# A change to a kernel

A Trainium2 kernel in raw Bass. Each change is traced through the code before it is run; then its result is given, and at the end why.

## The inputs

The reference program's inputs, by name, type and shape:

~~~text
x: float32 [4, 512, 512]
fside_BxSx1_0: float32 [4, 512, 1]
cond_2048: float32 [4, 512]
L1_cond_ada_w: float32 [512, 3072]
L1_cond_ada_b: float32 [3072]
L1_cond_qkv_w: float32 [512, 6144]
L1_cond_qkv_b: float32 [6144]
L1_cond_out_w: float32 [2048, 512]
L1_cond_out_b: float32 [512]
L1_cond_ffn_w1: float32 [512, 2048]
L1_cond_ffn_b1: float32 [2048]
L1_cond_ffn_w2: float32 [2048, 512]
L1_cond_ffn_b2: float32 [512]
~~~

## The kernel

This version passes the check below. Parts that the changes do not touch are left out, as marked.

~~~python
from contextlib import ExitStack
import numpy as np
import concourse.bass as bass
from concourse import mybir
F32 = mybir.dt.float32
F32R = mybir.dt.float32r
I32 = mybir.dt.int32
U16 = mybir.dt.uint16
BF16 = mybir.dt.bfloat16
F16 = mybir.dt.float16
ALU = mybir.AluOpType
ACT = mybir.ActivationFunctionType
AX = mybir.AxisListType
P = 128
B, T, D = 4, 512, 512
H, DH = 16, 128
F = 2048
# ... lines 18 to 20 left out
C = D // P
NT = T // P
KC = F // P
HALF = 1024
QUAD = 4
NHALF = 48
# ... lines 27 to 34 left out
ROWS = (slice(0, T // 2), slice(T // 2, T))
Y_PIECES = C + 1
LNS = 3
BANKS = {"out": (7, 4, 5, 6, 7), "mlp_out": (4, 5, 6, 7), "mlp_in": (4, 5, 6, 7, 0, 1, 2, 4, 5, 0, 1, 6, 7, 2, 0, 1)}
def mlp_in_users(bank, before=KC):
    return 1 + max((f for f in range(before) if BANKS["mlp_in"][f] == bank), default=-1)
# ... lines 41 to 47 left out
for _name, _n in (("bq", H), ("bk", H), ("bv", H), ("ob", C), ("b1", KC), ("b2", C),
                  ("ada_b", 6 * C), ("s", B * NT), ("cond", C * B)):
# ... lines 50 to 52 left out
def bisection_slots():
    places = [("out", u, r) for u in range(1, 4) for r in range(4)][2:-4]
    places += [("mlp_in", u, r) for u in range(4) for r in range(4) if (u or r == 3) and (u < 3 or r)]
    places += [("mlp_out", u, r) for u in range(4) for r in range(4)]
    del places[LEVEL - HEAD_STEPS]
    return {place: HEAD_STEPS + n for n, place in enumerate(places[:STEPS - HEAD_STEPS])}
SLOTS = bisection_slots()
# ... lines 60 to 65 stand in the diff
FAR = float(1 << 20)
UNIT = float(2.0 ** -(LEVEL + 1))
HOLD = 7
def places():
    place = {}
# ... lines 71 to 75 left out
    for unit in range(NUNIT):
        for j in range(2):
            place[unit_half(unit, j)] = (unit % 2, j)
# ... lines 79 to 87 left out
def unit_half(unit, j):
    return 22 + j if unit == 0 else NQKV + 2 * unit + j
def rows_half(n):
    at = n - unit_half(8, 0)
# ... lines 92 to 101 left out
PRE = tuple([v_half(1, 0), v_half(1, 1)] + [unit_half(u, j) for u in (6, 7, 8, 9) for j in range(2)])
EARLY = 4
ORDER = [n for n in range(EARLY)] + list(PRE) + [n for n in range(EARLY, NHALF) if n not in PRE]
AT = {n: k for k, n in enumerate(ORDER)}
AHEAD = EARLY + len(PRE)
# ... lines 107 to 110 left out
def mlp_place(n):
    return ("mlp_in", n // 4, n % 4) if n < KC else ("mlp_out", 0, n - KC)
# ... lines 113 to 118 left out
def is_first(b):
    return isinstance(b, int) and b == 0
def block_kernel(nc, x, cond, weights, ada_w, cols, out):
    ctx = ExitStack()
    with ctx:
# ... lines 124 to 159 left out
        gate_row = at("gate_row", [P, 2, D], F32, v_at)
        z = at("z", [P, NT, D], F32, v_at + 8192)
        x2 = at("x2", [P, NT, D], F32, v_at + 16384)
# ... lines 163 to 173 left out
        before = new("before", [P, P], F16)
        ada = new("ada", [P, 6 * C, B], F32)
        ada1 = new("ada1", [P, 2 * C], F32)
        ada2 = new("ada2", [P, 4 * C], F32)
# ... lines 178 to 209 left out
        gate_rows = nc.dram_tensor("gate_rows", (B * 2 * C, P), F32, kind="Internal").ap()
        by_rows = weights[unit_half(8, 0):unit_half(8, 0) + 8].rearrange("(u j) p n -> j p u n", j=2)
        bank = [ctx.enter_context(nc.psum_tensor(f"bank{i}", [P, 512], F32)) for i in range(8)]
# ... lines 213 to 232 left out
        zt_done, xt_full, xt_hi, xt_lo = sem("zt_done"), sem("xt_full"), sem("xt_hi"), sem("xt_lo")
        xt_lo0, xm_first = sem("xt_lo0"), sem("xm_first")
        f_done, g_done, h_hi, h_lo = sem("f_done"), sem("g_done"), sem("h_hi"), sem("h_lo")
        gates_turned, gates_copied = sem("gates_turned"), sem("gates_copied")
        y2_half, y2_tile, gated_ready, rows_saved, row_in = (sem("y2_half"), sem("y2_tile"), sem("gated_ready"),
# ... lines 238 to 247 left out
        y_added, y2_added = sem("y_added"), sem("y2_added")
        out_stored = sem("out_stored")
        waits_met = sem("waits_met")
        STORE_CREDIT = 16
# ... lines 252 to 256 left out
        def wait_apart(eng, signal, value):
            eng.wait_ge(signal, value)
            eng.sem_inc(waits_met, 1)
        desk_saved = [sem(f"desk_saved{i}") for i in range(DESKS)]
        def desk(k):
            turn = (k - EARLY) % DESKS
# ... lines 263 to 272 left out
        def w_wait(eng, b, n):
            if is_first(b) and n in PRE:
                eng.wait_ge(w_in[PLACE[n]], 16 * (w_credit(PLACE[n]) + before_in_place(n, PRE) + 1))
            elif is_first(b):
                eng.wait_ge(w_ready, AT[n] + 1)
            else:
                eng.wait_ge(w_in[PLACE[n]], b * (16 * USES[PLACE[n]]) + 16 * (TURN[n] + 1))
        @block.sync
        def _(sp):
            def save_split(k):
                n = ORDER[k]
                sp.wait_ge(w_ready, k + 1)
                if n in PRE:
# ... lines 286 to 292 stand in the diff
                    by = rows_half(ORDER[k])
                    if by is None:
                        sp.dma_start(wraw[:, k % 2, :], weights[ORDER[k]]).then_inc(raw_in[k % 2], 16)
                    else:
# ... lines 297 to 303 stand in the diff
                sp.wait_ge(w_saved[PLACE[n]], 16 * before_in_place(n, ORDER[:EARLY] + ORDER[AHEAD:]))
                sp.dma_start(w_place(n), scratch[n]).then_inc(w_in[PLACE[n]], 16)
            def load_split(b, n, freed, count):
                wait_apart(sp, freed, count)
                sp.dma_start(w_place(n), scratch[n]).then_inc(w_in[PLACE[n]], 16)
# ... lines 309 to 314 left out
            def load_qk(b, h):
                if h >= 2:
                    load_split(b, qk_half(h), k_done, b * H + (h - 1))
                else:
                    load_split(b, qk_half(h), y2_tile, b * OUT_TILES)
            def load_unit_half(b, u, half):
                n = unit_half(u, half)
                if u == 0:
                    load_split(b, n, v_done, b * H + H)
                elif u == 1:
                    load_split(b, n, k_done, b * H + (H - 1 + half))
                elif u in (2, 3) and half == 0:
                    load_split(b, n, pv_done, b * H + (H - 1 + u - 2))
                elif u < 6:
                    load_split(b, n, y_done, b * Y_PIECES + (u - 1 if u < 5 else Y_PIECES))
                elif u < 10:
                    load_split(b, n, f_done, b * KC + 4 * (u - 5))
# ... lines 332 to 336 left out
            def load_x(b):
                sp.dma_start(rank, seq(x_seq, b)).then_inc(xn_in, 16)
                row = cond[b:b + 1, :] if isinstance(b, int) else cond[bass.ds(b, 1), :]
                sp.dma_start(tb[:, :], row.to_broadcast([P, T])).then_inc(tb_in, 16)
            def load_x_again(b):
                sp.dma_start(xr[:, :, :].rearrange("p i d -> p (i d)"), seq(x_seq, b)).then_inc(xr_in, 16)
            def store(b):
# ... lines 344 to 352 stand in the diff
                sp.dma_start(gate_rows, gate_t[:, :]).then_inc(rows_saved, 16)
            def load_gate_row(b):
                wait_apart(sp, y_added, b + 1)
                rows = gate_rows.rearrange("(b k) p -> b (k p)", b=B)
                sp.dma_start(gate_row[:, :, :].rearrange("p k d -> p (k d)"), rows[b:b + 1].to_broadcast([P, 2 * D]))\
                    .then_inc(row_in, 16)
            def first_sequence():
                load_raw(2, AHEAD + 2)
                for k in range(EARLY):
                    save_split(k)
                wait_apart(sp, xm_ready, 1)
                load_x(1)
                save_gate_rows()
                for i in range(DESKS):
                    sp.wait_ge(desk_saved[i], 16 * len(range(i, len(PRE), DESKS)))
                for n in PRE:
                    if n in (v_half(1, 0), v_half(1, 1)):
                        load_ahead(n, v_done, QUAD)
                load_raw(AHEAD + 2, AT[unit_half(3, 0)])
                wait_apart(sp, pt_done, H * NT)
                load_x_again(1)
# ... lines 374 to 380 stand in the diff
                load_gate_row(0)
                load_raw(AT[unit_half(10, 0)] + 2, NHALF)
                save_split(NHALF - 2)
                save_split(NHALF - 1)
                for place in PLACES:
                    sp.wait_ge(w_saved[place], 16 * w_credit(place))
            def sequence(b, last=False):
# ... lines 388 to 391 left out
                if not last:
                    wait_apart(sp, xm_ready, b + 1)
# ... lines 394 to 403 left out
                if not last:
                    wait_apart(sp, pt_done, b * (H * NT) + H * NT)
# ... lines 406 to 414 left out
            sp.sem_inc(out_stored, STORE_CREDIT)
            for place in PLACES:
                sp.sem_inc(w_in[place], 16 * w_credit(place))
            for i in range(NT):
                sp.dma_start(rank[:, i * T:(i + 1) * T], x_seq[0][:, i * T:(i + 1) * T]).then_inc(x0_in[i], 16)
            sp.wait_ge(x0_in[NT - 1], 16)
            load_raw(0, 2)
            for c in range(C):
                sp.dma_start(adaw[:, c, :], ada_w[c * P:(c + 1) * P, :]).then_inc(ada_in, 16)
            load_x_again(0)
            first_sequence()
# ... lines 426 to 434 stand in the diff
            nc.gpsimd.memset(ident[:, :], 0.0).then_inc(ident_zero, 1)
            nc.gpsimd.memset(ones[:, :], 1.0).then_inc(ident_zero, 1)
            nc.gpsimd.memset(minus_half[:, :], -0.5).then_inc(consts_ready, 1)
            nc.gpsimd.memset(big[:, :], BIG).then_inc(consts_ready, 1)
            nc.gpsimd.memset(minus_half_big[:, :], -BIG / 2).then_inc(consts_ready, 1)
# ... lines 440 to 454 left out
            def split_lo(k):
                region, half = PLACE[ORDER[k]]
                span = slice(half * HALF, (half + 1) * HALF)
# ... lines 458 to 461 left out
            def split_early(k):
                region, half = PLACE[ORDER[k]]
# ... lines 464 to 467 left out
            def first_rows_lo(b):
                for c in range(C):
                    pool.wait_ge(xt_full, (b * LNS + 2) * C + (c + 1))
                    pool.wait_ge(xt_hi, (b * LNS + 2) * C + (c + 1))
                    nc.gpsimd.tensor_tensor(xT[:, 1, c, ROWS[0]], tmp[:, c, ROWS[0]],
                                            xT[:, 0, c, ROWS[0]].bitcast(F32), ALU.subtract).then_inc(xt_lo0, 1)
            def scale_low():
                nc.gpsimd.tensor_scalar(low[:, :], keys16[:, :, 0], UNIT, None, ALU.mult).then_inc(low_scaled, 1)
            def split_on_desk(k):
                if k == HOLD:
                    wait_apart(pool, cand_ready, LEVEL + 1)
                turn = (k - EARLY) // DESKS
                if turn:
                    pool.wait_ge(desk_saved[(k - EARLY) % DESKS], 16 * turn)
# ... lines 482 to 486 left out
            def finish_modulation():
# ... lines 488 to 490 left out
                nc.gpsimd.tensor_tensor(ada[:, :, :], ada[:, :, :],
                                        ada_b.unsqueeze(2).to_broadcast([P, 6 * C, B]), ALU.add)
                pool.drain()
                for part in (1, 4):
                    nc.gpsimd.tensor_scalar(ada[:, part * C:(part + 1) * C, :], ada[:, part * C:(part + 1) * C, :],
                                            1.0, None, ALU.add)
                pool.drain()
                nc.gpsimd.tensor_copy(ada1[:, :], ada[:, 0:2 * C, 0]).then_inc(ada_ready, 1)
# ... lines 499 to 501 left out
                nc.gpsimd.tensor_tensor(gates[:, :, 1, :], gate2, b2.unsqueeze(1).to_broadcast([P, B, C]), ALU.mult)\
                    .then_inc(gated_ready, 1)
            def first_sequence():
                for k in range(AHEAD, NHALF):
                    if ORDER[k] == qk_half(4):
# ... lines 507 to 512 stand in the diff
            scale_low()
            for k in range(EARLY):
                split_early(k)
            for k in range(EARLY, AHEAD):
                split_on_desk(k)
            finish_modulation()
            first_sequence()
            for b in range(1, B):
                if b < B - 1:
                    clear_diagonal(b + 1, *range(NT))
                first_rows_lo(b)
        @block.scalar
        def _(act_e):
# ... lines 526 to 544 left out
                nc.scalar.mul(far_cand[:, :], cand[:, :], -FAR / unit(t, LEVEL)).then_inc(far_ready, 1)
                act_e.wait_ge(far_ready, t * 2 + 1)
                act_e.wait_ge(ties_counted, t + 1)
                nc.scalar.activation(low[:, :], low[:, :], ACT.Identity, bias=far_cand[:, :], scale=FAR / unit(t, LEVEL))\
                    .then_inc(far_ready, 1)
            def ln_root(k, lo=0, hi=NT):
# ... lines 551 to 558 stand in the diff
                    nc.scalar.activation(tmp[:, c, rows], bank[c][:, rows], ACT.Identity,
                                         bias=shift[:, c:c + 1], scale=scale1[:, c:c + 1]).then_inc(xt_full, 1)
            def split_hi(b, n, freed, count):
                if not is_first(b) or AT[n] < AHEAD:
                    return
                region, half = PLACE[n]
                act_e.wait_ge(freed, count)
                k = AT[n]
                if TURN[n]:
                    act_e.wait_ge(w_saved[PLACE[n]], 16 * before_in_place(n, ORDER[:EARLY] + ORDER[AHEAD:]))
# ... lines 569 to 577 left out
            def split_qk(b, h):
                if h >= 2:
                    split_hi(b, qk_half(h), k_done, b * H + (h - 1))
                else:
                    split_hi(b, qk_half(h), y2_tile, b * OUT_TILES)
            def split_unit(b, u, *halves_of_it):
                for half in halves_of_it or (0, 1):
                    n = unit_half(u, half)
                    if u == 0:
                        split_hi(b, n, v_done, b * H + H)
                    elif u == 1:
                        split_hi(b, n, k_done, b * H + H)
                    elif u < 6:
                        split_hi(b, n, y_done, b * Y_PIECES + (u - 1 if u < 5 else Y_PIECES))
                    elif u < 10:
                        split_hi(b, n, f_done, b * KC + 4 * (u - 5))
                    else:
                        split_hi(b, n, y2_half, b * OUT_HALVES + (2 * (u - 10) + half + 1))
            def v_part(b, idx):
                act_e.wait_ge(v_done, b * H + (idx + 1))
                if b and idx == 0:
                    act_e.wait_ge(y2_added, b * OUT_TILES)
                if idx == QUAD:
                    act_e.wait_ge(out_stored, b * 16 + STORE_CREDIT)
                bk = bank[4 + idx] if idx < 4 else bank[7]
                nc.scalar.copy(v[:, (idx // 4) % 2, 0, idx % 4, :], bk[:, :]).then_inc(v_hi, 1)
            def qk_part(b, h):
# ... lines 605 to 609 left out
                nc.scalar.activation(qk[:, 1, 0, :], bank[5 if h else 2][:, :], ACT.Identity,
                                     bias=col("bk", h))\
# ... lines 612 to 639 left out
            def refill(b, h, half):
                if h in (3, 7):
                    split_v(b, h // QUAD + 2, half)
                elif h == 11:
                    split_unit(b, 0, half)
            def sequence(b, last=False):
# ... lines 646 to 664 left out
                next_count(("out", 1, 3))
                split_unit(b, 2, 1)
                for r in range(4):
                    if r % 2 == 0:
                        split_unit(b, 3, r // 2)
# ... lines 670 to 678 stand in the diff
                    next_count(mlp_place(n))
                    f = n - GELU_LAG
                    if f < 0:
                        continue
                    act_e.wait_ge(f_done, b * KC + (f + 1))
                    if f >= 4:
                        act_e.wait_ge(h_lo, b * KC + (f - 3))
                    bk = bank[BANKS["mlp_in"][f]]
                    nc.scalar.activation(tmp[:, f % 4, :], bk[:, :], ACT.Gelu,
                                         bias=col("b1", f)).then_inc(g_done, 1)
                    nc.scalar.activation(act[:, 0, f, :], bk[:, :], ACT.Gelu,
# ... lines 690 to 692 left out
                    elif f % 4 == 1 and f > 4:
                        split_unit(b, 5 + f // 4, 1)
                for u in range(4):
                    for r in range(4):
# ... lines 697 to 700 left out
                        if 4 * u + r >= GELU_LAG:
                            next_count(("mlp_out", u, r))
                        if (u, r) == (0, 2):
                            split_unit(b, 10, 0)
                        elif (u, r) == (1, 2):
                            split_unit(b, 11, 0)
                        elif (u, r) == (2, 0):
                            split_unit(b, 11, 1)
                            if not last:
                                ln_root(b * LNS + LNS + 1)
                        elif not last and (u, r) in ((2, 3), (3, 1)):
                            split_v(b + 1, 0, u - 2)
                if not last:
                    ln_hi(b * LNS + LNS + 1, ada1[:, 0:C], ada1[:, C:2 * C])
# ... lines 715 to 723 left out
            act_e.wait_ge(ada_done, 1)
            nc.scalar.copy(ada[:, :, :].rearrange("p m b -> p (m b)"), bank[0][:, 0:6 * C * B]).then_inc(ada_raw, 1)
            ln_root(0, 0, NT // 2)
            act_e.wait_ge(ada_ready, 1)
            act_e.wait_ge(gates_turned, 1)
# ... lines 729 to 736 stand in the diff
                sequence(b)
            sequence(B - 1, last=True)
        @block.vector
        def _(dve):
            V = nc.vector
            def count(t, step):
                end = count_split(t)
                src = keys16[:, :end, 1] if step < LEVEL else low[:, :end]
                with nc.allow_low_precision(reason=EXACT):
                    V.tensor_scalar(passed_v[:, :end], src, cand[:, :], None, op0=ALU.is_ge, op1=ALU.add,
                                    accum_out=cnt_v[:, :]).then_inc(counted_v, 1)
                if is_t0(t):
                    far = TOP_BIT / (1 << step % LEVEL) / 2 * unit(t, step)
                    V.tensor_scalar(bounds[:, 0:1], cand[:, :], -far, None, ALU.add)
                    V.tensor_scalar(bounds[:, 1:2], cand[:, :], far, None, ALU.add)
# ... lines 752 to 756 left out
            def topk_rowmax(t):
# ... lines 758 to 765 left out
                src = small[:, COLS["s"][0]:COLS["s"][1]].rearrange("p (b i) -> p b i", b=B)
                V.tensor_scalar(scur[:, :], src[:, t, :], float(np.float32(T ** -0.5)), None, ALU.mult)
            def topk_adj(t, lo, hi):
                dve.wait_ge(xexp_done, t * NT + hi)
                V.reciprocal(rinv[:, lo:hi], nxsum[:, lo:hi])
                dve.drain()
                V.tensor_tensor(factor[:, lo:hi], rinv[:, lo:hi], scur[:, lo:hi], ALU.mult)
                dve.drain()
                dve.wait_ge(tb_in, t * 16 + 16)
                for i in range(lo, hi):
                    V.scalar_tensor_tensor(adj[:, i, :], tb[:, :], factor[:, i:i + 1], adj[:, i, :],
                                           ALU.mult, ALU.mult).then_inc(adj_ready, 1)
                dve.drain()
            def topk_keys(t, lo, hi):
                for i in range(lo, hi):
# ... lines 781 to 790 left out
            def topk_move(t, step):
# ... lines 792 to 796 left out
                else:
                    V.tensor_scalar(step_up[:, :], total(step)[:, 0:1], float(KTOP - P * NCOUNT // 2) - 0.5, bit,
                                    ALU.is_gt, ALU.mult)
                    dve.drain()
                    move = V.tensor_scalar(cand[:, :], cand[:, :], step_up[:, :], -bit / 2, ALU.add, ALU.add)
# ... lines 802 to 841 left out
            def normalise(k, src, parts, lo=0, hi=NT):
                take_moments(lo, hi, parts)
                scale_rows(k, src, lo, hi)
            def take_moments(lo, hi, parts):
                dve.drain()
                for i in range(lo, hi):
                    ins = V.bn_aggr(meanvar[:, i, :], stats[:, i, 0:parts, :].rearrange("p a s -> p (a s)"))
                ins.then_inc(var_ready, 1)
                dve.drain()
                for i in range(lo, hi):
                    V.tensor_scalar(var[:, i:i + 1], meanvar[:, i, 1:2], EPS, None, ALU.add)
                dve.drain()
            def scale_rows(k, src, lo, hi):
                dve.wait_ge(std_ready, k + 1)
                V.reciprocal(rstd[:, lo:hi], std[:, lo:hi])
                dve.drain()
                V.tensor_tensor(newt[:, lo:hi], rstd[:, lo:hi], rstd[:, lo:hi], ALU.mult)
                dve.drain()
                V.scalar_tensor_tensor(newt[:, lo:hi], newt[:, lo:hi], -0.5, var[:, lo:hi], ALU.mult, ALU.mult)
                dve.drain()
                V.scalar_tensor_tensor(rstd[:, lo:hi], newt[:, lo:hi], 1.5, rstd[:, lo:hi], ALU.add, ALU.mult)
                dve.drain()
                for i in range(lo, hi):
                    V.tensor_scalar(z[:, i, :], src[:, i, :], meanvar[:, i, 0:1], rstd[:, i:i + 1],
                                    ALU.subtract, ALU.mult).then_inc(z_ready, 1)
            def modulate_lo(k, rows=slice(0, T), done=xt_lo):
                for c in range(C):
                    dve.wait_ge(xt_full, k * C + (c + 1))
                    dve.wait_ge(xt_hi, k * C + (c + 1))
                    V.tensor_tensor(xT[:, 1, c, rows], tmp[:, c, rows], xT[:, 0, c, rows].bitcast(F32),
                                    ALU.subtract).then_inc(done, 1)
            def v_part(b, idx):
                dve.wait_ge(v_hi, b * H + (idx + 1))
                bk = bank[4 + idx] if idx < 4 else bank[7]
# ... lines 876 to 879 left out
            def qk_part(b, h):
# ... lines 881 to 883 left out
                biased_lo(qk[:, 1, 1, :], bank[5 if h else 2][:, :], col("bk", h), qk[:, 1, 0, :]).then_inc(k_lo, 1)
            def topk_under_head(t, h):
                if h == 0:
                    topk_rowmax(t)
                elif h == 1:
                    topk_adj(t, 0, 2)
                elif h == 2:
                    topk_adj(t, 2, NT)
                    topk_keys(t, 0, 1)
                elif h == 3:
                    topk_keys(t, 1, 3)
                elif h == 4:
                    topk_keys(t, 3, NT)
                    start_level(t, 0)
                elif h >= FIRST_TOTAL:
                    count(t, h + 1 - FIRST_TOTAL)
            def head(b, h, last):
                tile = h * NT
                for i in range(NT + 1):
# ... lines 903 to 909 left out
                    if i < NT:
                        V.tensor_scalar(nbias[:, i:i + 1], rowmax[:, i:i + 1], -SCALE, None, ALU.mult)\
                            .then_inc(nbias_ready, 1)
                    if i:
                        V.tensor_scalar(prob[:, i - 1, :], prob[:, i - 1, :], rinv[:, i - 1:i], None, ALU.mult)\
# ... lines 915 to 929 left out
            def gate(gated, u, bias, gates, bk, rows=slice(0, T)):
                V.tensor_scalar(yT[:, u, rows], bk[:, rows], col(bias, u), gates[:, u:u + 1],
                                ALU.add, ALU.mult).then_inc(gated, 1)
            def hidden_lo(b, f):
                dve.wait_ge(h_hi, b * KC + (f + 1))
                V.tensor_tensor(act[:, 1, f, :], tmp[:, f % 4, :], act[:, 0, f, :].bitcast(F32),
                                ALU.subtract).then_inc(h_lo, 1)
            def sequence(b, last=False):
                src = ada[:, 2 * C:6 * C, b] if isinstance(b, int) else \
                    ada[:, 2 * C:6 * C, bass.ds(b, 1)].rearrange("p c a -> p (c a)")
                V.tensor_copy(ada2[:, :], src)
# ... lines 941 to 945 left out
                    head(b, h, last)
                def step_at(place):
                    if not last and place in SLOTS:
                        topk_step(b + 1, SLOTS[place])
                def attn_gate(u, half=0):
# ... lines 951 to 962 stand in the diff
                        V.tensor_tensor(x2[:, i, :], x2[:, i, :], gate_row[:, 1, :], ALU.add)
                    dve.drain()
                def add_back(u, base, bk, lo=0, hi=NT):
                    part = slice(u * P, (u + 1) * P)
                    return V.tensor_tensor(x2[:, lo:hi, part], base[:, lo:hi, part],
                                           bank[bk][:, 0:(hi - lo) * P].rearrange("p (i j) -> p i j", i=hi - lo),
                                           ALU.add)
# ... lines 970 to 985 left out
                attn_add(3, 0)
                dve.drain()
                row_stats(x2, 0, 0, D, range(0, NT // 2))
                normalise(b * LNS + 2, x2, 1, 0, NT // 2)
                attn_gate(3, 1)
# ... lines 991 to 998 stand in the diff
                                x2[:, :, :].rearrange("p i d -> p (i d)"),
                                xm[:, :, :].rearrange("p i d -> p (i d)"), ALU.add)
                dve.drain()
                for n in range(KC + LOW_LAG):
                    step_at(mlp_place(n))
                    if n >= LOW_LAG:
                        hidden_lo(b, n - LOW_LAG)
                for u in range(4):
                    for r in range(4):
                        if 4 * u + r >= LOW_LAG:
                            step_at(("mlp_out", u, r))
                        if not last and ("mlp_out", u, r) == RANK_SLOT:
                            next_modulation(b + 1)
                            topk_mask(b + 1)
                            row_stats(xm, 0, 0, D)
                            normalise(b * LNS + LNS + 1, xm, 1)
                add_gated_bias()
                for t in range(OUT_TILES - 1):
# ... lines 1017 to 1023 stand in the diff
                V.tensor_copy(ada1[:, :], src)
            topk_rowmax(0)
            topk_adj(0, 0, 2)
            topk_adj(0, 2, NT)
            topk_keys(0, 0, NT)
            start_level(0, 0)
# ... lines 1030 to 1032 left out
            row_stats(xm, 0, 0, D, range(0, NT // 2))
            take_moments(0, NT // 2, 1)
            masked_rows(NT // 2, NT).then_inc(xm_ready, 1)
            scale_rows(0, xm, 0, NT // 2)
            row_stats(xm, 0, 0, D, range(NT // 2, NT))
            normalise(1, xm, 1, NT // 2, NT)
            modulate_lo(0, ROWS[0])
            modulate_lo(1, ROWS[1])
# ... lines 1041 to 1043 left out
            for b in range(1, B - 1):
                sequence(b)
            sequence(B - 1, last=True)
        @block.tensor
        def _(pe):
            def mm3(dst, w_hi_ap, w_lo_ap, x_hi_ap, x_lo_ap, first, last):
                pe.matmul(dst, w_hi_ap, x_hi_ap, start=first, stop=False)
                pe.matmul(dst, w_hi_ap, x_lo_ap, start=False, stop=False)
                return pe.matmul(dst, w_lo_ap, x_hi_ap, start=False, stop=last)
# ... lines 1053 to 1070 left out
            def transpose_z(k, tiles=range(NT), chunks=range(C)):
                for i in tiles:
                    pe.wait_ge(z_ready, k * NT + (i + 1))
                    for c in chunks:
                        ins = pe.transpose(bank[c][:, i * P:(i + 1) * P], z[:, i, c * P:(c + 1) * P], ident[:, :])
                        if i == tiles[-1]:
                            ins.then_inc(zt_done, 1)
            def v_mm(bk, m, c):
                part, rows = slice(c * T, (c + 1) * T), slice(m * P, (m + 1) * P)
                return mm3(bk[:, :], xT[:, 0, c, rows], xT[:, 1, c, rows], w[:, 0, 0, part], w[:, 0, 1, part],
                           c == 0, c == C - 1)
            def first_v_tiles(b):
                for c in range(C):
                    if c % 2 == 0:
                        w_wait(pe, b, v_half(0, c // 2))
                    part = slice(c * T, (c + 1) * T)
                    pe.wait_ge(xt_hi, (b * LNS + 1) * C + (c + 1))
# ... lines 1088 to 1092 left out
                    for m in range(NT - 1):
                        ins = pe.matmul(bank[4 + m][:, :], xT[:, 1, c, m * P:(m + 1) * P], w[:, 0, 0, part],
                                        start=False, stop=c == C - 1)
                        if c == C - 1:
                            ins.then_inc(v_done, 1)
            def v_tiles_by_rows():
                for c in range(C):
                    if c % 2 == 0:
                        w_wait(pe, 0, v_half(0, c // 2))
                    part = slice(c * T, (c + 1) * T)
                    pe.wait_ge(xt_hi, c + 1)
                    for m in range(NT // 2):
                        x_hi = xT[:, 0, c, m * P:(m + 1) * P]
                        pe.matmul(bank[4 + m][:, :], x_hi, w[:, 0, 0, part], start=c == 0, stop=False)
                        pe.matmul(bank[4 + m][:, :], x_hi, w[:, 0, 1, part], start=False, stop=False)
                transpose_z(0, range(NT // 2, NT))
                for c in range(C):
                    part = slice(c * T, (c + 1) * T)
                    pe.wait_ge(xt_lo, c + 1)
                    for m in range(NT // 2):
                        ins = pe.matmul(bank[4 + m][:, :], xT[:, 1, c, m * P:(m + 1) * P], w[:, 0, 0, part],
                                        start=False, stop=c == C - 1)
                        if c == C - 1:
                            ins.then_inc(v_done, 1)
                for c in range(C):
                    pe.wait_ge(xt_hi, C + c + 1)
                    pe.wait_ge(xt_lo, C + c + 1)
                    ins = v_mm(bank[6], NT // 2, c)
                ins.then_inc(v_done, 1)
            def v_tile(b, idx):
# ... lines 1123 to 1125 left out
                for c in range(C):
                    if m == 0 and c % 2 == 0:
                        w_wait(pe, b, v_half(q, c // 2))
                    ins = v_mm(bank[7], m, c)
                ins.then_inc(v_done, 1)
            def qk_proj(b, h):
                w_wait(pe, b, qk_half(h))
                for which, done in ((0, q_done), (1, k_done)):
                    bk = bank[(4 if h else 1) + which]
                    if h == 1:
                        pe.wait_ge(v_lo, b * H + (which + 1))
                    for c in range(C):
                        part = slice((h % 2) * HALF + c * 2 * P + which * P, (h % 2) * HALF + c * 2 * P + which * P + P)
                        ins = mm3(bk[:, :], w[:, 1, 0, part], w[:, 1, 1, part], xT[:, 0, c, :], xT[:, 1, c, :],
                                  c == 0, c == C - 1)
                    ins.then_inc(done, 1)
            def head(b, h, last):
                pe.wait_ge(q_lo, b * H + (h + 1))
                pe.wait_ge(k_lo, b * H + (h + 1))
                for i in range(NT):
                    rows = slice(i * P, (i + 1) * P)
                    mm3(bank[i][:, :], qk[:, 0, 0, rows], qk[:, 0, 1, rows], qk[:, 1, 0, :], qk[:, 1, 1, :],
# ... lines 1148 to 1154 left out
                if h == H - 1:
                    wide(b, "out", 0, 9, KC - 1, y_done)
                    wide(b, "out", 1, 0, 6, y_done)
                pe.wait_ge(prob_ready, b * (H * NT) + (h * NT + NT))
                for j in range(NT):
                    for i in range(NT):
                        ins = pe.transpose(bank[j][:, i * P:(i + 1) * P], prob[:, i, j * P:(j + 1) * P], ident[:, :])
                    ins.then_inc(pt_done, 1)
                if h + QUAD < H:
                    v_tile(b, h + QUAD)
                elif h < H - 1:
# ... lines 1166 to 1174 left out
                for j in range(NT):
                    pe.wait_ge(pt_lo, b * (H * NT) + (h * NT + j + 1))
                    part = slice(m * P, (m + 1) * P)
                    ins = mm3(bank[6][:, :], v[:, q % 2, 0, j, part], v[:, q % 2, 1, j, part],
                              probT[:, 0, j, :], probT[:, 1, j, :], j == 0, j == NT - 1)
                ins.then_inc(pv_done, 1)
            def transpose_back(b, u, gated, back, tiles=range(NT), half=0):
                pe.wait_ge(gated, b * Y_PIECES + (u + 1 + half))
                for i in tiles:
                    bk, at = (BACK_LAST, i - NT // 2) if half else (u, i)
                    ins = pe.transpose(bank[bk][:, at * P:(at + 1) * P], yT[:, u, i * P:(i + 1) * P], ident[:, :])
                ins.then_inc(back, 1)
            def wide(b, phase, u, lo, hi, done, rows=slice(0, T), half=0):
                for kc in range(lo, hi):
                    if kc % 8 == 0:
                        w_wait(pe, b, unit_half(u, kc // 8))
                    if kc >= KC - 2:
                        pe.wait_ge(o_lo, b * H + (kc + 2))
                    part = slice(kc * P, (kc + 1) * P)
                    ins = mm3(bank[BANKS[phase][u + half]][:, rows], w[:, u % 2, 0, part], w[:, u % 2, 1, part],
                              act[:, 0, kc, rows], act[:, 1, kc, rows], kc == 0, kc == KC - 1)
# ... lines 1196 to 1207 stand in the diff
                    for t in range(OUT_TILES):
                        if kc == 0:
                            pe.wait_ge(h_hi, b * KC + mlp_in_users(BANKS["mlp_out"][t]))
                        out_mm(t, kc)
                        ins = out_mm(t, kc + 1)
                        if t == OUT_TILES - 1:
                            ins.then_inc(y2_half, 1)
                        if t % 2:
                            between(b, ("mlp_out", kc // 4, kc % 4 + t // 2), last)
                for half in range(2):
# ... lines 1218 to 1226 stand in the diff
                    return
                if place in SLOTS:
                    take_total(b + 1, SLOTS[place])
                if place == RANK_SLOT:
                    take_ranks(b + 1)
                if place == LN1_SLOT:
                    transpose_z(b * 2 + 2)
            def mlp_in(b, last):
                def mm_hi(f, c, rows):
                    part = slice(c * T + f * P, c * T + (f + 1) * P)
                    pe.matmul(bank[4 + f][:, rows], w[:, 0, 0, part], xT[:, 0, c, rows], start=c == 0, stop=False)
                    pe.matmul(bank[4 + f][:, rows], w[:, 0, 1, part], xT[:, 0, c, rows], start=False, stop=False)
                def mm_lo(f, c, rows):
                    part = slice(c * T + f * P, c * T + (f + 1) * P)
                    return pe.matmul(bank[4 + f][:, rows], w[:, 0, 0, part], xT[:, 1, c, rows], start=False,
                                     stop=c == C - 1)
                def mm(f, c, rows=slice(0, T)):
                    unit = 4 + f // 4
                    part = slice(c * T + (f % 4) * P, c * T + (f % 4 + 1) * P)
                    return mm3(bank[BANKS["mlp_in"][f]][:, rows], w[:, unit % 2, 0, part], w[:, unit % 2, 1, part],
                               xT[:, 0, c, rows], xT[:, 1, c, rows], c == 0, c == C - 1)
                for half in range(2):
                    for c in range(C):
                        if c % 2 == 0:
                            w_wait(pe, b, unit_half(4, c // 2))
                        if not half and c == C - 1:
                            transpose_z(b * 2 + 1, range(NT // 2, NT), range(C - 1))
                        pe.wait_ge(xt_hi, (b * LNS + 2 + half) * C + (c + 1))
                        for f in range(4):
                            if not half and c == 0 and BANKS["mlp_in"][f] == BACK_LAST:
                                pe.wait_ge(y_added, b + 1)
                            mm_hi(f, c, ROWS[half])
                        if not half and c == C - 1:
                            transpose_z(b * 2 + 1, range(NT // 2, NT), range(C - 1, C))
                        if half:
                            pe.wait_ge(xt_lo, (2 * b + 2) * C + (c + 1))
                        else:
                            pe.wait_ge(xt_lo0, b * C + (c + 1))
                        for f in range(4):
                            ins = mm_lo(f, c, ROWS[half])
                            if half and c == C - 1:
                                ins.then_inc(f_done, 1)
                between(b, ("mlp_in", 0, 3), last)
                for f in range(4, KC):
                    if mlp_in_users(BANKS["mlp_in"][f], f):
                        pe.wait_ge(h_hi, b * KC + mlp_in_users(BANKS["mlp_in"][f], f))
                    for c in range(C):
                        if f % 4 == 0 and c % 2 == 0:
                            w_wait(pe, b, unit_half(4 + f // 4, c // 2))
                        ins = mm(f, c)
                    ins.then_inc(f_done, 1)
                    between(b, ("mlp_in", f // 4, f % 4), last)
            def sequence(b, first=False, last=False):
                if first:
                    v_tiles_by_rows()
                else:
                    pe.wait_ge(y2_added, b * OUT_TILES - 1)
                    first_v_tiles(b)
                qk_proj(b, 0)
                if not first:
                    pe.wait_ge(y2_added, b * OUT_TILES)
# ... lines 1288 to 1291 left out
                wide(b, "out", 0, KC - 1, KC, y_done)
                between(b, ("out", 1, 2), last)
                wide(b, "out", 1, 10, KC, y_done)
# ... lines 1295 to 1300 left out
                wide(b, "out", 3, 0, KC, y_done, ROWS[0])
                transpose_back(b, 2, y_gated, y_back)
                wide(b, "out", 3, 0, 2, y_done, ROWS[1], 1)
                transpose_back(b, 3, y_gated, y_back, range(0, NT // 2))
                wide(b, "out", 3, 2, KC, y_done, ROWS[1], 1)
# ... lines 1306 to 1308 left out
                mlp_out(b, last)
            pe.wait_ge(consts_ready, CONSTS)
            c0 = COLS["cond"][0]
            for step in range(STEPS):
# ... lines 1313 to 1316 left out
                if step >= ADA_STEP:
                    m = step - ADA_STEP
                    for c in range(C):
                        ins = pe.matmul(bank[0][:, m * B:(m + 1) * B], adaw[:, c, m * P:(m + 1) * P],
                                        small[:, c0 + c * B:c0 + (c + 1) * B], start=c == 0, stop=c == C - 1)
            ins.then_inc(ada_done, 1)
# ... lines 1323 to 1355 left out
def kernel(x, fside_BxSx1_0, cond_2048, L1_cond_ada_w, L1_cond_ada_b, L1_cond_qkv_w, L1_cond_qkv_b,
# ... lines 1357 to 1363 left out
    def columns(a):
# ... lines 1365 to 1378 left out
~~~

## The check

Each version is built for the chip and then run in the instruction-level simulator with its race detector on. The run must end, and the outputs must be finite and agree with the reference within bounds. A version can fail by a data race, a semaphore race, a deadlock, NaN or inf, wrong values, a read of memory that it has not written, or a refusal by the build. The simulator fills memory that was never written with NaN and refuses most reads of bytes that still belong to an earlier tile.

## Change 1, to the kernel above

~~~diff
--- before.py
+++ after.py
@@ -60,6 +60,7 @@
 OUT_TILES = NT
 BACK_LAST = 7
 OUT_HALVES = 6
+COLUMN_HALVES = (slice(0, D // 2), slice(D // 2, D))
 RANK_SLOT = ("mlp_out", 1, 1)
 LN1_SLOT = ("mlp_out", 3, 2)
 ADA_STEP = 8
@@ -286,7 +287,7 @@
                     sp.dma_start(scratch[n], desk(k).bitcast(F32)).then_inc(desk_saved[(k - EARLY) % DESKS], 16)
                 else:
                     sp.dma_start(scratch[n], w_place(n)).then_inc(w_saved[PLACE[n]], 16)
-            def load_raw(lo, hi):
+            def load_raw(lo, hi, saves=True):
                 for k in range(lo, hi):
                     if k >= 2:
                         sp.wait_ge(w_ready, k - 1)
@@ -297,7 +298,7 @@
                         at = (by[0] % 2 * 4 + 2 * by[1]) * P
                         sp.dma_start(wraw[:, k % 2, :].rearrange("p (u n) -> p u n", u=C),
                                      by_rows[by[0] // 2][:, :, at:at + 2 * P]).then_inc(raw_in[k % 2], 16)
-                    if k >= EARLY + 2:
+                    if k >= EARLY + 2 and saves:
                         save_split(k - 2)
             def load_ahead(n, freed, count):
                 wait_apart(sp, freed, count)
@@ -344,9 +345,9 @@
                 wait_apart(sp, y2_added, (b + 1) * OUT_TILES)
                 sp.dma_start(seq(out_seq, b), x2[:, :, :].rearrange("p i d -> p (i d)"))\
                     .then_inc(out_stored, 16)
-            def store_tile(t):
-                wait_apart(sp, y2_added, (B - 1) * OUT_TILES + t + 1)
-                sp.dma_start(out[B - 1].rearrange("(p i) d -> p i d", p=P)[:, t, :], x2[:, t, :])\
+            def store_tile(t, columns=slice(0, D), half=0):
+                wait_apart(sp, y2_added, (B - 1) * OUT_TILES + t + 1 + half)
+                sp.dma_start(out[B - 1].rearrange("(p i) d -> p i d", p=P)[:, t, columns], x2[:, t, columns])\
                     .then_inc(out_stored, 16)
             def save_gate_rows():
                 wait_apart(sp, gates_copied, 1)
@@ -374,7 +375,10 @@
                 load_raw(AT[unit_half(3, 0)], AT[unit_half(10, 0)])
                 for u in (6, 7, 8, 9):
                     if u == 7:
-                        load_raw(AT[unit_half(10, 0)], AT[unit_half(10, 0)] + 2)
+                        for half in range(2):
+                            save_split(AT[unit_half(5, half)])
+                    elif u == 8:
+                        load_raw(AT[unit_half(10, 0)], AT[unit_half(10, 0)] + 2, saves=False)
                     for half in range(2):
                         load_ahead(unit_half(u, half), f_done, 4 * (u - 5))
                 sp.wait_ge(rows_saved, 16)
@@ -426,9 +430,11 @@
             for b in range(1, B - 1):
                 sequence(b)
             sequence(B - 1, last=True)
-            for t in range(OUT_TILES):
+            for t in range(OUT_TILES - 1):
                 store_tile(t)
-            sp.wait_ge(out_stored, 16 * (B - 1 + OUT_TILES) + STORE_CREDIT)
+            for half, columns in enumerate(COLUMN_HALVES):
+                store_tile(OUT_TILES - 1, columns, half)
+            sp.wait_ge(out_stored, 16 * (B + OUT_TILES) + STORE_CREDIT)
         @block.gpsimd
         def _(pool):
             minus_inf = pool.to_reg(float("-inf"))
@@ -507,6 +513,8 @@
                         clear_diagonal(1, 0, 1)
                     if ORDER[k] == qk_half(5):
                         clear_diagonal(1, 2, 3)
+                    if ORDER[k] == unit_half(5, 0):
+                        first_rows_lo(0)
                     split_lo(k)
             clear_diagonal(0, *range(NT))
             pool.wait_ge(cand_ready, 1)
@@ -551,8 +559,10 @@
                 act_e.wait_ge(var_ready, k + 1)
                 nc.scalar.activation(std[:, lo:hi], meanvar[:, lo:hi, 1], ACT.Sqrt, bias=eps[:, :])\
                     .then_inc(std_ready, 1)
-            def ln_hi(k, shift, scale1, rows=slice(0, T)):
+            def ln_hi(k, shift, scale1, rows=slice(0, T), root_at=None):
                 for c in range(C):
+                    if c == root_at:
+                        ln_root(k + 1, NT // 2, NT)
                     act_e.wait_ge(zt_done, k * C + (c + 1))
                     nc.scalar.activation(xT[:, 0, c, rows], bank[c][:, rows], ACT.Identity,
                                          bias=shift[:, c:c + 1], scale=scale1[:, c:c + 1]).then_inc(xt_hi, 1)
@@ -670,9 +680,8 @@
                     next_count(("out", 2, r))
                 split_unit(b, 4)
                 ln_root(b * LNS + 2, 0, NT // 2)
-                ln_hi(b * LNS + 2, ada2[:, C:2 * C], ada2[:, 2 * C:3 * C], ROWS[0])
+                ln_hi(b * LNS + 2, ada2[:, C:2 * C], ada2[:, 2 * C:3 * C], ROWS[0], C - 1)
                 split_unit(b, 5, 0)
-                ln_root(b * LNS + 3, NT // 2, NT)
                 ln_hi(b * LNS + 3, ada2[:, C:2 * C], ada2[:, 2 * C:3 * C], ROWS[1])
                 split_unit(b, 5, 1)
                 for n in range(KC + GELU_LAG):
@@ -729,8 +738,7 @@
             nc.scalar.copy(gate_t[:, :], bank[4][0:B * 2 * C, 0:P]).then_inc(gates_copied, 1)
             for i in range(DESKS):
                 act_e.wait_ge(desk_saved[i], 16 * len(range(i, len(PRE), DESKS)))
-            ln_hi(0, ada1[:, 0:C], ada1[:, C:2 * C], ROWS[0])
-            ln_root(1, NT // 2, NT)
+            ln_hi(0, ada1[:, 0:C], ada1[:, C:2 * C], ROWS[0], C // 2)
             ln_hi(1, ada1[:, 0:C], ada1[:, C:2 * C], ROWS[1])
             sequence(0)
             for b in range(1, B - 1):
@@ -951,12 +959,13 @@
                     dve.wait_ge(y_done, b * Y_PIECES + (u + 1 + half))
                     gate(y_gated, u, "ob", ada2[:, 0:C], bank[BANKS["out"][u + half]],
                          ROWS[half] if u == C - 1 else slice(0, T))
-                def mlp_finish(t):
+                def mlp_finish(t, columns=slice(0, D), half=0):
                     bk = bank[BANKS["mlp_out"][t]]
-                    dve.wait_ge(y2_tile, b * OUT_TILES + (t + 1))
-                    V.tensor_tensor(bk[:, :], bk[:, :], gate_row[:, 0, :], ALU.mult)
+                    dve.wait_ge(y2_tile, b * OUT_TILES + (t + 1 + half))
+                    V.tensor_tensor(bk[:, columns], bk[:, columns], gate_row[:, 0, columns], ALU.mult)
                     dve.drain()
-                    V.tensor_tensor(x2[:, t, :], x2[:, t, :], bk[:, :], ALU.add).then_inc(y2_added, 1)
+                    V.tensor_tensor(x2[:, t, columns], x2[:, t, columns], bk[:, columns], ALU.add)\
+                        .then_inc(y2_added, 1)
                 def add_gated_bias():
                     dve.wait_ge(row_in, b * 16 + 16)
                     for i in range(NT):
@@ -991,8 +1000,6 @@
                 attn_add(3, 1).then_inc(y_added, 1)
                 dve.drain()
                 row_stats(x2, 0, 0, D, range(NT // 2, NT))
-                if is_first(b):
-                    modulate_lo(b * LNS + 2, ROWS[0], xt_lo0)
                 normalise(b * LNS + 3, x2, 1, NT // 2, NT)
                 modulate_lo(b * LNS + 3, ROWS[1])
                 V.tensor_tensor(x2[:, :, :].rearrange("p i d -> p (i d)"),
@@ -1017,7 +1024,10 @@
                     mlp_finish(t)
                 if not last:
                     modulate_lo(b * LNS + LNS + 1)
-                mlp_finish(OUT_TILES - 1)
+                    mlp_finish(OUT_TILES - 1)
+                else:
+                    for half, columns in enumerate(COLUMN_HALVES):
+                        mlp_finish(OUT_TILES - 1, columns, half)
             def next_modulation(t):
                 src = ada[:, 0:2 * C, t] if isinstance(t, int) else \
                     ada[:, 0:2 * C, bass.ds(t, 1)].rearrange("p c a -> p (c a)")
@@ -1196,12 +1206,13 @@
                     if kc == KC - 1:
                         ins.then_inc(done, 1)
             def mlp_out(b, last):
-                def out_mm(t, kc):
+                def out_mm(t, kc, columns=slice(0, D)):
                     region, half = PLACE[unit_half(8 + kc // 4, kc % 4 // 2)]
                     rows = slice(t * P, (t + 1) * P)
                     parts = w[:, region, :, half * HALF:(half + 1) * HALF].rearrange("p a (u k n) -> p a u k n", u=C, k=2)
-                    return mm3(bank[BANKS["mlp_out"][t]][:, :], act[:, 0, kc, rows], act[:, 1, kc, rows],
-                               parts[:, 0, :, kc % 2, :], parts[:, 1, :, kc % 2, :], kc == 0, kc == KC - 1)
+                    chunks = slice(columns.start // P, columns.stop // P)
+                    return mm3(bank[BANKS["mlp_out"][t]][:, columns], act[:, 0, kc, rows], act[:, 1, kc, rows],
+                               parts[:, 0, chunks, kc % 2, :], parts[:, 1, chunks, kc % 2, :], kc == 0, kc == KC - 1)
                 for kc in range(0, KC - 4, 2):
                     w_wait(pe, b, unit_half(8 + kc // 4, kc % 4 // 2))
                     pe.wait_ge(h_lo, b * KC + (kc + 2))
@@ -1218,9 +1229,10 @@
                     w_wait(pe, b, unit_half(11, half))
                 pe.wait_ge(h_lo, b * KC + KC)
                 for t in range(OUT_TILES):
-                    for kc in range(KC - 4, KC):
-                        ins = out_mm(t, kc)
-                    ins.then_inc(y2_tile, 1)
+                    for columns in COLUMN_HALVES if last and t == OUT_TILES - 1 else (slice(0, D),):
+                        for kc in range(KC - 4, KC):
+                            ins = out_mm(t, kc, columns)
+                        ins.then_inc(y2_tile, 1)
                     between(b, ("mlp_out", 3, t), last)
             def between(b, place, last):
                 if last:
~~~

### Trace

1. Hunks in order.
- `COLUMN_HALVES`: columns 0:256 and 256:512.
- `load_raw`: gains `saves`.
- `store_tile`: gains columns and half; uses `y2_added`, `out_stored`.
- SP `first_sequence`: the saves of unit 5 move to u==7, the raw loads of unit 10 to u==8.
- Tail stores: three whole tiles and two half tiles.
- Pool: `first_rows_lo(0)` before the split of unit_half(5,0).
- `ln_hi`: optional `ln_root(k + 1, ...)` inside the chunk loop, at C-1 in `sequence` and at C//2 at the start.
- DVE: `mlp_finish` by columns; `modulate_lo` into `xt_lo0` for b=0 removed; last tile in halves when last.
- PE: `out_mm` by columns; bank 7 finished in two halves when last.

2. Do the SP saves and raw loads still pair up? With PRE holding units 6 to 9, ORDER places unit_half(10,0) directly after unit_half(5,1). The old call `load_raw(AT10, AT10+2)` therefore saved k-2 = the two halves of unit 5. The new code saves those two explicitly at u==7, then loads both raw pieces with `saves=False`. Each is saved once. The later `load_raw(AT10 + 2, NHALF)` saves AT10 onward. The count agrees.

3. Can the later raw load hang? At u==7 SP waits w_ready for unit 5, then f_done 8, which needs only units 4 and 5. At u==8 the raw loads wait w_ready k-1, already met by unit 5's splits. Unit 10 is split by ACT under `split_unit(b, 10, 0)` in mlp_out, long after. SP's earlier f_done waits do not depend on unit 10. Unit 7's load follows the save of unit 5 in the same region. No cycle.

4. Output stores. `out_stored` receives B-1 = 3 whole-sequence stores, 3 tiles and 2 halves, 8 DMAs. The final wait is 16*(4+4) + 16 with the credit: equal. For tile 3 the waits are y2_added 12+4 and 12+5. DVE increments 3 times for tiles 0 to 2 and twice for tile 3, so 17 is reached. `y2_tile` likewise reaches 17 and DVE waits 16 then 17.

5. Shapes in `out_mm`. Columns 256:512 give chunks 2:4, so the moving operand is [128, 2, 128] = 256 elements and the destination is 256 columns. For kc 12..15 start is False. Bank 7 was opened full-width at kc 0, so its bits are set. The shapes agree.

6. The b=0 `xt_lo0` producer. PE waits `xt_lo0, b * C + (c + 1)`, values 1..4. Pool now makes them after xt_full and xt_hi at 2*4+c+1. ACT runs `ln_hi(2)` before `split_unit(b, 5, 0)`, so Pool's wait does not need the split it precedes. The unit 4 splits come earlier on Pool. Later sequences add 4 each, now all from Pool. The operands are SBUF only, so Pool may take them. tmp ROWS[0] is next overwritten by Gelu after f_done, which follows PE's xt_lo0 waits. This place closes.

7. Can `ln_root` inside `ln_hi` deadlock? In `sequence`, ACT at c==3 waits var_ready 3b+4, made by DVE in `normalise(b * LNS + 3, ...)` after attn_add(3,1). That needs PE's back transposes. PE in mlp_in, half 0, c==0, f==3 (bank 7) already waits `y_added, b + 1`, so those transposes precede it. Removal of the DVE `modulate_lo` at b=0 is what avoids a circular wait there: it would have needed xt_full 12 before var_ready. At the start, `row_stats` and the moments of tiles 2 and 3 show no wait on xt. No cycle shows.

8. What did the old place of `ln_root` order? Formerly ACT read all of bank[0..3][:, ROWS[0]], both for xT and for tmp, and only then raised std_ready. DVE's `scale_rows` waits `std_ready, k + 1` before it raises z_ready, and PE's transposes of tiles 2 and 3 wait z_ready. Thus PE could not write bank[3] before the tmp read of bank[3].
Now, with root_at C-1, std_ready rises before chunk 3 is read. PE at half 0, c==3 transposes chunks 0..2; bank[0..2] are covered by its earlier xt_lo0 wait 3. It then waits xt_hi for chunk 3, runs mm_hi, and issues `transpose_z(b * 2 + 1, range(NT // 2, NT), range(C - 1, C))` into bank[3][:, 256:512]. The xt_lo0 wait for chunk 3 comes after that. ACT's second activation, `nc.scalar.activation(tmp[:, c, rows], bank[c][:, rows], ...)`, reads bank[3][:, 0:256] after the xt_hi increment. Nothing orders the two. The columns are disjoint, yet they share one 2 KiB bank and all quadrants. The Trainium skill's PSUM page says such a pair of engines raises PSUM_COLLISION even at disjoint columns.

9. The same at kernel start. `ln_hi(0, ..., ROWS[0], C // 2)` raises std_ready before chunks 2 and 3. `v_tiles_by_rows` waits xt_hi 4, issues matmuls, and then `transpose_z(0, range(NT // 2, NT))` writes bank[3][:, 256:384] on z_ready alone. ACT's order covers bank[2], since xt_hi 4 follows its tmp read. The tmp read of bank[3] is not covered. DVE runs `normalise(1, ...)` before `modulate_lo(0, ROWS[0])`, so z_ready carries no knowledge of xt_full 4. This is the first unordered place met; matmuls on PE may hide it in time, but no wait does.

10. The last tile. PE for last, t==3: 12 matmuls into bank 7 columns 0:256, y2_tile becomes 16; at once 12 more into bank 7 columns 256:512. `between` is not reached between the halves, and no wait lies there. DVE's `mlp_finish(3, 0:256, 0)` waits y2_tile 16, then reads and writes bk = bank 7 columns 0:256 and reads it again for x2. If DVE has finished tiles 0 to 2 it starts while PE is still writing the second half. The passing code keeps split halves apart: out unit 3 uses banks 6 and 7, and its turned-back half goes to BACK_LAST. Here both engines meet in bank 7. Bank-level ordering is broken again, and here the overlap in time is likely, since DVE starts from PE's mid-stream increment.

11. Other effects of step 7's move. std[:, 2:4] and meanvar tiles 2:4 are disjoint from tiles 0:2, and z tiles 2 and 3 are not read by the first-half transposes. tmp ROWS[1] is disjoint from ROWS[0]. No byte race there.

12. Weighing: counts, shapes and waits hold. Three pairs of engines touch one PSUM bank with no order: ACT against PE in bank 3 at the start and in each sequence, DVE against PE in bank 7 at the end. The Trainium skill's rule is to guard PSUM by bank and quadrant, not by address. The forecast is a PSUM bank conflict. The doubt left is whether the detector goes by bank or by byte.

Verdict before the run: it fails with a data race (chance of passing: 17 in 100).

### Result

The version failed with a data race.

~~~text
PsumBankConflict: PSUM bank conflict (core 0): PE WRITE(bank3) and the earlier Activation READ(bank3) both use PSUM bank 3, partitions 0-31, and nothing orders them: the earlier instruction is Activation instruction #54 and engine PE is only synchronized with Activation instructions through #53.
Prior Instruction I-1225 : ACT Activation out=[dt.float32@tmp_68_set+1536:[[2048, 128], [1, 256]]] in=[dt.float32@bank3_set:[[512, 128], [1, 256]], dt.float32@ada1_78_set+3:[[8, 128], [1, 1]], dt.float32@ada1_78_set+7:[[8, 128], [1, 1]], 0] func=ActivationFunctionType.Identity  update:S[xt_full]++1
Current Instruction I-8589 :  PE Matmult out=[dt.float32@bank3_set+256:[[512, 128], [1, 128]]] in=[dt.float32@ident_73_set:[[128, 128], [1, 128]], dt.float32@z_66_set+1408:[[2048, 128], [1, 128]]] start_tensor_calc=True stop_tensor_calc=True is_transpose=True tile_size=(128, 128) tile_position=(0, 0) 
~~~

## Trying a fix

Step 9 found this: Activation #54 is the `tmp` read of bank3 columns 0:256, while PE's transpose writes from +256, synchronized only through #53. PE needs `xt_full` before touching bank3. Steps 8 and 10 need mending too; a separate bank keeps the final halves overlapping.

~~~diff
--- before.py
+++ after.py
@@ -62,4 +62,5 @@
 OUT_HALVES = 6
 COLUMN_HALVES = (slice(0, D // 2), slice(D // 2, D))
+SPLIT_BANK = 3
 RANK_SLOT = ("mlp_out", 1, 1)
 LN1_SLOT = ("mlp_out", 3, 2)
@@ -961,5 +962,5 @@
                          ROWS[half] if u == C - 1 else slice(0, T))
                 def mlp_finish(t, columns=slice(0, D), half=0):
-                    bk = bank[BANKS["mlp_out"][t]]
+                    bk = bank[SPLIT_BANK if half else BANKS["mlp_out"][t]]
                     dve.wait_ge(y2_tile, b * OUT_TILES + (t + 1 + half))
                     V.tensor_tensor(bk[:, columns], bk[:, columns], gate_row[:, 0, columns], ALU.mult)
@@ -1116,4 +1117,5 @@
                         pe.matmul(bank[4 + m][:, :], x_hi, w[:, 0, 0, part], start=c == 0, stop=False)
                         pe.matmul(bank[4 + m][:, :], x_hi, w[:, 0, 1, part], start=False, stop=False)
+                pe.wait_ge(xt_full, C)
                 transpose_z(0, range(NT // 2, NT))
                 for c in range(C):
@@ -1207,10 +1209,13 @@
                         ins.then_inc(done, 1)
             def mlp_out(b, last):
-                def out_mm(t, kc, columns=slice(0, D)):
+                def pieces(t):
+                    return COLUMN_HALVES if last and t == OUT_TILES - 1 else (slice(0, D),)
+                def out_mm(t, kc, columns):
+                    bk = bank[SPLIT_BANK if columns.start else BANKS["mlp_out"][t]]
                     region, half = PLACE[unit_half(8 + kc // 4, kc % 4 // 2)]
                     rows = slice(t * P, (t + 1) * P)
                     parts = w[:, region, :, half * HALF:(half + 1) * HALF].rearrange("p a (u k n) -> p a u k n", u=C, k=2)
                     chunks = slice(columns.start // P, columns.stop // P)
-                    return mm3(bank[BANKS["mlp_out"][t]][:, columns], act[:, 0, kc, rows], act[:, 1, kc, rows],
+                    return mm3(bk[:, columns], act[:, 0, kc, rows], act[:, 1, kc, rows],
                                parts[:, 0, chunks, kc % 2, :], parts[:, 1, chunks, kc % 2, :], kc == 0, kc == KC - 1)
                 for kc in range(0, KC - 4, 2):
@@ -1220,6 +1225,7 @@
                         if kc == 0:
                             pe.wait_ge(h_hi, b * KC + mlp_in_users(BANKS["mlp_out"][t]))
-                        out_mm(t, kc)
-                        ins = out_mm(t, kc + 1)
+                        for columns in pieces(t):
+                            out_mm(t, kc, columns)
+                            ins = out_mm(t, kc + 1, columns)
                         if t == OUT_TILES - 1:
                             ins.then_inc(y2_half, 1)
@@ -1230,5 +1236,5 @@
                 pe.wait_ge(h_lo, b * KC + KC)
                 for t in range(OUT_TILES):
-                    for columns in COLUMN_HALVES if last and t == OUT_TILES - 1 else (slice(0, D),):
+                    for columns in pieces(t):
                         for kc in range(KC - 4, KC):
                             ins = out_mm(t, kc, columns)
@@ -1270,4 +1276,5 @@
                             mm_hi(f, c, ROWS[half])
                         if not half and c == C - 1:
+                            pe.wait_ge(xt_full, (b * LNS + 2) * C + C)
                             transpose_z(b * 2 + 1, range(NT // 2, NT), range(C - 1, C))
                         if half:
~~~

Both `xt_full` waits follow all four `tmp` reads, and ACT reaches them without needing the held transposes. Later increments come in ACT order after those counted. Bank 3 is free in the last `mlp_out`: PE's last `xt_lo` wait covers its readers, and `kc == 0` opens it afresh. Counts stay the same. The remaining risk is a left-out user of bank 3 or a fault hidden behind this one, such as in the moved saves; passing is likelier. Chance of passing: 80 in 100.

The patched version passed the check.

The run confirms that the reported pair is ordered and that the version passes the check; it was not run on a chip. The patch cures the fault: PE waits for the `tmp` reads that it must follow, and the last tile's halves no longer share a bank. No part of the change is given up, but PE issues twice the matmuls for that tile in the last sequence. The `mlp_in` wait and `SPLIT_BANK` were not tested alone.

## Why change 1 failed

The deciding rule is the Trainium skill's PSUM page: guard by bank and quadrant, disjoint columns included. Before the change, `ln_root(1, NT // 2, NT)` stood after the whole of `ln_hi(0, ...)`, so z_ready implied both reads of every chunk. If the accesses overlap on a chip, PSUM_COLLISION and wrong read data follow; several matmuls before the transpose may hide it in time.

The trace in hindsight. Step 9 decided it and holds: it named the place and the very pair that the check reported. The result settles step 12's doubt, since the check refused accesses to disjoint columns of one bank.

The places of steps 8 and 10 were not reached by the first run. The patched version mends both, so its pass does not show that either would have failed alone; by the printed lines, both pairs were unordered within one bank in change 1. That no other use of bank 3 falls in the last `mlp_out` rests partly on left-out lines.

The counts of step 4 stand in the patched version, with 8 DMAs plus the credit and 17 for `y2_added` and `y2_tile`. Step 5's full-width opening of bank 7 no longer applies: each half now opens its own columns at `kc == 0`, the first in bank 7 and the second in bank 3. Steps 2 and 7 lean partly on left-out lines, such as ORDER's unit numbering and DVE's `attn_add`.

To carry over. When a signal is raised earlier, list the accesses that it used to follow and now precedes. For each one, check that some other wait still orders it with the other engine's accesses. In PSUM, count every access to the same bank and quadrant, at whatever columns.
